# A change to a kernel

A Trainium2 kernel in raw Bass for eight cores. Each change is traced through the code before it is run; then its result is given, and at the end why.

## The inputs

From the reference program:

~~~python
kernel_name = 'mk_seq_postln_d1_jaxref_r4_d6ad85'
_drawn_inputs = setup_inputs
def setup_inputs(seed: int=0):
    np.random.seed(seed)
    _w = jnp.asarray
    def _L0_attn_setup():
        import jax, jax.numpy as jnp
        import numpy as np
        B, S, D = (8, 512, 256)
        key = jax.random.key(seed)
        kx, kw, kb = jax.random.split(key, 3)
        x = jax.random.normal(kx, (B, S, D), dtype=jnp.float32)
        W = jax.random.normal(kw, (3 * D, D), dtype=jnp.float32) * (1.0 / np.sqrt(D))
        b = jax.random.normal(kb, (3 * D,), dtype=jnp.float32) * 0.01
        return {'x': x, 'W': W, 'b': b}
    _L0_attn_in = _L0_attn_setup()
    def _L0_ffn_setup():
        import jax, jax.numpy as jnp
        import numpy as np
        EMB = 256
        FF = 4 * EMB
        def _ternary(w):
            scale = jnp.maximum(jnp.mean(jnp.abs(w)), 1e-08)
            w_t = jnp.clip(jnp.round(w / scale), -1.0, 1.0)
            return w + jax.lax.stop_gradient(w_t - w)
        key = jax.random.key(seed)
        kx, k1, k2, kb1, kb2 = jax.random.split(key, 5)
        x = jax.random.normal(kx, (4, 512, EMB), dtype=jnp.float32)
        lim1 = 1.0 / np.sqrt(EMB)
        lim2 = 1.0 / np.sqrt(FF)
        W1 = jax.random.uniform(k1, (FF, EMB), jnp.float32, -lim1, lim1)
        b1 = jax.random.uniform(kb1, (FF,), jnp.float32, -lim1, lim1)
        W2 = jax.random.uniform(k2, (EMB, FF), jnp.float32, -lim2, lim2)
        b2 = jax.random.uniform(kb2, (EMB,), jnp.float32, -lim2, lim2)
        return {'x': x, 'W1': W1, 'b1': b1, 'W2': W2, 'b2': b2}
    _L0_ffn_in = _L0_ffn_setup()
    _d = {'L0_attn_x': _L0_attn_in['x'], 'L0_attn_W': _L0_attn_in['W'], 'L0_attn_b': _L0_attn_in['b'], 'L0_ffn_W1': _L0_ffn_in['W1'], 'L0_ffn_b1': _L0_ffn_in['b1'], 'L0_ffn_W2': _L0_ffn_in['W2'], 'L0_ffn_b2': _L0_ffn_in['b2']}
    _x0 = _d['L0_attn_x']
    _d['L0_attn_x'] = jax.random.normal(jax.random.fold_in(jax.random.key(seed), 1), (8, 1024, 256), dtype=_x0.dtype)
    del _x0
    return _d
def setup_inputs(seed=0):
    import zlib
    import numpy as np
    out = dict(_drawn_inputs(seed))
    spreads = {}
    factors = {'L0_attn_b': 4.936, 'L0_ffn_b1': 23.028, 'L0_ffn_b2': 64.0}
    for name, (base, spread) in spreads.items():
        noise = np.random.default_rng([zlib.crc32(name.encode()), seed]).standard_normal(out[name].shape)
        drawn = base * np.exp(spread * noise) if base else spread * noise
        out[name] = jnp.asarray(drawn.astype(out[name].dtype))
    for name, factor in factors.items():
        out[name] = (out[name] * factor).astype(out[name].dtype)
    return out
~~~

## The kernel

This version passes the check below. Parts that the changes do not touch are left out, as marked.

~~~python
from contextlib import ExitStack
import concourse.bass as bass
from concourse import mybir
ALU = mybir.AluOpType
ACT = mybir.ActivationFunctionType
F32 = mybir.dt.float32
F32R = mybir.dt.float32r
AX_X = mybir.AxisListType.X
CORES = 8
P = 128
HALF = 512
LN_EPS = 1e-5
MIN_SCALE = 1e-8
W1, W2 = 0, 1
def postln_block_kernel(nc, x, x_t, w_qk, w_v, cols, rows, w1_t, w2_t, out):
    S, D = x.shape
    DC = D // P
    TILES = S // P
    NH = S // HALF
    TPH = HALF // P
    FF = w1_t.shape[2]
    FC = FF // P
    U = NH * FC
    DV = D + 2
    SCALE = 1.0 / D
    L = 2 * TILES
    assert D & (D - 1) == 0 and NH == 2 and DC == 2 and TILES == 8 and FC == 8
    PIECES = [(0, HALF // 2), (HALF // 2, HALF), (HALF, S)]
    def pieces_for(last_column):
        return len([a for a, _ in PIECES if a < last_column])
    with ExitStack() as ctx:
        def sb(name, shape, dt=F32):
            return ctx.enter_context(nc.sbuf_tensor(name, shape, dt))
        def sem(name):
            return ctx.enter_context(nc.semaphore(name))
        ones = sb("ones", [P, P])
        neg_half, eps, zero = sb("neg_half", [P, 1]), sb("eps", [P, 1]), sb("zero", [P, 1])
        gelu_of_zero = sb("gelu_of_zero", [P, 1])
        column = sb("column", [P, FC + P])
        b1_col, identity = column[:, 0:FC], column[:, FC:]
        b2_row = sb("b2_row", [P, D])
        bqk = sb("bqk", [P, DC])
        g_bias, v_bias = sb("g_bias", [P, DC]), sb("v_bias", [P, DV])
        m_hi, m_lo = sb("m_hi", [P, DC, D], F32R), sb("m_lo", [P, DC, D], F32R)
        wv_hi, wv_lo = sb("wv_hi", [P, DC, DV], F32R), sb("wv_lo", [P, DC, DV], F32R)
        w1 = sb("w1", [P, DC, FF], F32R)
        w2 = sb("w2", [P, FC, D], F32R)
        tern = [w1[:].rearrange("p a b -> p (a b)"), w2[:].rearrange("p a b -> p (a b)")]
        PARTS = 4
        PART = D * FF // P // PARTS
        abs_part, part_sum = sb("abs_part", [P, 2, PARTS]), sb("part_sum", [P, 2, 2])
        scale, cut = sb("scale", [P, 2]), sb("cut", [P, 2])
        CONSTS = 6
        xt_hi, xt_lo = sb("xt_hi", [P, DC, S], F32R), sb("xt_lo", [P, DC, S], F32R)
        g_hi, g_lo = sb("g_hi", [P, DC, S], F32R), sb("g_lo", [P, DC, S], F32R)
        v_scaled, v_hl = sb("v_scaled", [P, D]), sb("v_hl", [P, TILES, 2, D], F32R)
        p_f = sb("p_f", [P, 2, S])
        p_hi, p_lo = sb("p_hi", [P, TILES, S], F32R), sb("p_lo", [P, TILES, S], F32R)
        x1 = sb("x1", [P, TILES, D])
        s_max, s_bias = sb("s_max", [P, TILES]), sb("s_bias", [P, TILES])
        p_sum, p_rsum = sb("p_sum", [P, TILES]), sb("p_rsum", [P, TILES])
        stats, mean_var = sb("stats", [P, L, 6]), sb("mean_var", [P, L, 2])
        var_eps, neg_mean = sb("var_eps", [P, L]), sb("neg_mean", [P, L])
        rstd, shift = sb("rstd", [P, L]), sb("shift", [P, L])
        xt_raw = p_f[:].rearrange("p h (c n) -> p h c n", c=DC)
        h_f = p_f[:].rearrange("p a (c n) -> p (a c) n", n=HALF)
        RH = 4
        with ExitStack() as early:
            def sb_early(name, shape):
                return early.enter_context(nc.sbuf_tensor(name, shape, F32))
            abs_w = sb_early("abs_w", [P, 2, D * FF // P])
            wqk = sb_early("wqk", [P, DC, 2 * D + 2])
            wv_raw = sb_early("wv_raw", [P, DC, D])
            tern_raw = sb_early("tern_raw", [P, 2, D * FF // P])
            v_f = sb_early("v_f", [P, TILES, DV])
        wq, bq_bk, wk = wqk[:, :, 0:D], wqk[:, :, D:D + 2], wqk[:, :, D + 2:]
# ... lines 77 to 79 left out
        def second_half_in(p_part):
            return p_part[:].rearrange("p a (b n) -> p (a b) n", n=HALF)[:, 0:FC, :]
        h_hi, h_lo = [h0_hi[:], second_half_in(p_hi)], [h0_lo[:], second_half_in(p_lo)]
        psum = ctx.enter_context(nc.psum_tensor("psum", [P, 8, HALF], F32))
        SCORE_PAIRS = 3
        def ps_scores(j):
            return psum[:, 2 * (j % SCORE_PAIRS):2 * (j % SCORE_PAIRS) + 2, :]
        ps_m = psum[:, 0:DC, 0:D + 2]
        ps_bias = psum[:, 2, 0:2 * DC].rearrange("p (c z) -> p c z", z=2)
        ps_g = [psum[:, bank, :] for bank in (4, 5, 7, 6)]
        ps_v = [psum[:, bank, 0:DV] for bank in (6, 7, 2, 7, 6, 7, 6, 7)]
        ps_sums = psum[:, 6, 0:2]
        ACC = [7, 4, 6, 5, 7, 4, 6, 7, 4, 6, 7, 4, 6, 7, 4, 6]
        ps_acc = [psum[:, bank, :] for bank in ACC]
        def used_before(k):
            return max([n + 1 for n in range(k) if ACC[n] == ACC[k]])
        ps_t = psum[:, 2:2 + DC, :]
        UP = [0, 1, 5]
        ps_h = [psum[:, UP[u % len(UP)], :] for u in range(U)]
        wqk_loaded = [sem(f"wqk_loaded{f}") for f in range(DC)]
        wv_loaded, bv_loaded, b2_loaded, cols_loaded = sem("wv_loaded"), sem("bv_loaded"), sem("b2_loaded"), sem("cols_loaded")
        xt_loaded = [sem(f"xt_loaded{n}") for n in range(len(PIECES))]
        tern_loaded = [sem("w1_loaded"), sem("w2_loaded")]
        x_loaded = [sem(f"x_loaded{h}") for h in range(NH)]
        out_stored = sem("out_stored")
        const_set, bqk_set, dot_set = sem("const_set"), sem("bqk_set"), sem("dot_set")
        m_psum, bias_psum = sem("m_psum"), sem("bias_psum")
        m_hi_act, m_hi_dve, m_lo_set = sem("m_hi_act"), sem("m_hi_dve"), sem("m_lo_set")
        wv_hi_set, wv_lo_set, wb_hi_set, wb_lo_set, bias_set = sem("wv_hi_set"), sem("wv_lo_set"), sem("wb_hi_set"), sem("wb_lo_set"), sem("bias_set")
        sign_set, abs_set, abs_summed, abs_psum = sem("sign_set"), sem("abs_set"), sem("abs_summed"), sem("abs_psum")
        scale_set, cut_set, tern_set = sem("scale_set"), sem("cut_set"), sem("tern_set")
        xt_hi_set, xt_lo_set = sem("xt_hi_set"), sem("xt_lo_set")
        g_psum, g_hi_set, g_lo_set = sem("g_psum"), sem("g_hi_set"), sem("g_lo_set")
        v_psum, v_taken, v_scaled_set = sem("v_psum"), sem("v_taken"), sem("v_scaled_set")
# ... lines 114 to 121 left out
        b2_added = sem("b2_added")
# ... lines 123 to 127 left out
        def norms_by_act(count):
            return len([k for k in range(count) if k not in NORM_BY_DVE])
        def wait_normed(engine, count):
            engine.wait_ge(normed_act, norms_by_act(count))
            engine.wait_ge(normed_dve, count - norms_by_act(count))
        block = ctx.enter_context(nc.Block())
        @block.sync
        def _(sp):
            for f in range(DC):
                sp.dma_start(wqk[:, f, :], w_qk[:, f, :]).then_inc(wqk_loaded[f], 16)
            for n, (a, b) in enumerate(PIECES):
                half, first = a // HALF, a % HALF
                some = slice(first, first + b - a)
                sp.dma_start(xt_raw[:, half, :, some], x_t[half, :, :, some]).then_inc(xt_loaded[n], 16)
                if n == 1:
                    sp.dma_start(wv_raw[:], w_v).then_inc(wv_loaded, 16)
            sp.dma_start(v_bias[:, 0:D], rows[:, 0:D].broadcast_to([P, D])).then_inc(bv_loaded, 16)
            sp.dma_start(tern_raw[:, W1, :], w1_t.rearrange("p a b -> p (a b)")).then_inc(tern_loaded[W1], 16)
            sp.dma_start(tern_raw[:, W2, :], w2_t.rearrange("p a b -> p (a b)")).then_inc(tern_loaded[W2], 16)
            for h in range(NH):
                tiles = slice(h * TPH, (h + 1) * TPH)
                sp.dma_start(x1[:, tiles, :], x_view[:, tiles, :]).then_inc(x_loaded[h], 16)
            sp.dma_start(column[:], cols).then_inc(cols_loaded, 16)
            sp.dma_start(b2_row[:], rows[:, D:].broadcast_to([P, D])).then_inc(b2_loaded, 16)
            stores = 0
            for tiles in STORES:
                wait_normed(sp, TILES + tiles.stop)
                sp.dma_start(out_view[:, tiles, :], x1[:, tiles, :]).then_inc(out_stored, 16)
                stores += 1
            sp.wait_ge(out_stored, 16 * stores)
        @block.tensor
        def _(pe):
            def products(dst, terms, start=True, stop=True):
                for n, (lhs, rhs) in enumerate(terms):
                    last = nc.tensor.matmul(dst, lhs, rhs, start=start and n == 0,
                                            stop=stop and n == len(terms) - 1)
                return last
            def split_terms(l_hi, l_lo, r_hi, r_lo):
                return [(l_lo, r_hi), (l_hi, r_lo), (l_hi, r_hi)]
            def setup():
                pe.wait_ge(const_set, 1)
                for n in range(WARM_UP):
                    products(psum[:, 7, 0:P], [(ones[:], ones[:])])
                for f in range(DC):
                    pe.wait_ge(wqk_loaded[f], 16)
                    for c in range(DC):
                        last = nc.tensor.matmul(ps_m[:, c, :], wk[:, f, c * P:(c + 1) * P], wq_b[:, f, :],
                                                start=f == 0, stop=f == DC - 1)
                last.then_inc(m_psum, 1)
                for c in range(DC):
                    last = products(ps_bias[:, c, :], [(wq[:, f, c * P:(c + 1) * P], bq_bk[:, f, :])
                                                       for f in range(DC)])
                last.then_inc(bias_psum, 1)
            def values(j):
                rows_j = slice(j * P, (j + 1) * P)
                pe.wait_ge(xt_lo_set, pieces_for((j + 1) * P))
                if j == 0:
                    pe.wait_ge(wv_lo_set, 1)
                    pe.wait_ge(wb_lo_set, 1)
                elif j == 2:
                    pe.wait_ge(bias_set, 1)
                elif j == 3:
                    pe.wait_ge(v_taken, 2)
                elif j == TPH:
                    pe.wait_ge(scale_set, W1 + 1)
                elif j > TPH:
                    pe.wait_ge(g_lo_set, min(DC + j - TPH, NH * DC))
                    if j == TILES - 1:
                        pe.wait_ge(v_taken, j - 1)
                products(ps_v[j], [t for k in range(DC) for t in split_terms(
                    xt_hi[:, k, rows_j], xt_lo[:, k, rows_j], wv_hi[:, k, :], wv_lo[:, k, :])]).then_inc(v_psum, 1)
            def g_unit(u):
                half, c = u // DC, u % DC
                pe.wait_ge(xt_lo_set, pieces_for((half + 1) * HALF))
                if half:
                    pe.wait_ge(v_taken, TPH + c)
                columns = slice(half * HALF, (half + 1) * HALF)
                m_c = slice(c * P, (c + 1) * P)
                for k in range(DC):
                    if u == 0:
                        pe.wait_ge([m_hi_act, m_hi_dve][k], 1)
                    products(ps_g[u], [(m_hi[:, k, m_c], part[:, k, columns]) for part in (xt_lo, xt_hi)],
                             start=k == 0, stop=False)
                for k in range(DC):
                    if u == 0:
                        pe.wait_ge(m_lo_set, k + 1)
                    last = nc.tensor.matmul(ps_g[u], m_lo[:, k, m_c], xt_hi[:, k, columns], start=False,
                                            stop=k == DC - 1)
                last.then_inc(g_psum, 1)
            def scores(j):
                rows_j = slice(j * P, (j + 1) * P)
                if j % TPH == 0:
                    pe.wait_ge(g_lo_set, DC * (j // TPH + 1))
                if j == 0:
                    pe.wait_ge(xt_lo_set, len(PIECES))
                if j == 1:
                    pe.wait_ge(v_taken, 3)
                if j >= SCORE_PAIRS:
                    pe.wait_ge(exp_done, j - SCORE_PAIRS + 1)
                for half in range(NH):
                    columns = slice(half * HALF, (half + 1) * HALF)
                    last = products(ps_scores(j)[:, half, :], [t for k in range(DC) for t in split_terms(
                        g_hi[:, k, rows_j], g_lo[:, k, rows_j], xt_hi[:, k, columns], xt_lo[:, k, columns])])
                last.then_inc(s_psum, 1)
            def totals(n):
                if n == W1:
                    pe.wait_ge(bqk_set, 2)
                pe.wait_ge(abs_summed, n + 1)
                pe.wait_ge(v_taken, [1, 7][n])
                products(ps_sums, [(ones[:], part_sum[:, n, :])]).then_inc(abs_psum, 1)
            def mix_part(i, js):
                rows_i = slice(i * P, (i + 1) * P)
                if 0 in js:
                    if i == 0:
                        pe.wait_ge(v_taken, TILES)
                    elif i == 2:
                        pe.wait_ge(scale_set, W2 + 1)
# ... lines 245 to 262 left out
            def mix(i):
                mix_part(i, range(TILES))
            def first_mixes():
                for js in (range(TILES - 3), [TILES - 3], [TILES - 2], [TILES - 1]):
                    for i in range(FIRST):
                        mix_part(i, js)
            def transpose_half(half):
                wait_normed(pe, TPH * (half + 1))
                if half:
                    pe.wait_ge(t_lo_set, DC)
                else:
                    pe.wait_ge(cols_loaded, 16)
                    pe.wait_ge(exp_done, TILES)
                for c in range(DC):
                    for i in range(TPH):
                        last = nc.tensor.transpose(ps_t[:, c, i * P:(i + 1) * P],
                                                   x1[:, half * TPH + i, c * P:(c + 1) * P], identity[:])
                    last.then_inc(t_psum, 1)
            def up(u):
                half, f = u // FC, u % FC
                if f == 0:
                    pe.wait_ge(t_lo_set, DC * (half + 1))
                if u == 0:
                    pe.wait_ge(tern_set, 2 * PARTS)
                if u == 2:
                    pe.wait_ge(acc_free, 4)
                if u >= len(UP):
                    pe.wait_ge(gelu_done, u - len(UP) + 1)
                products(ps_h[u], [(w1[:, k, f * P:(f + 1) * P], part[:, half, k, :])
                                   for part in (x1t_lo, x1t_hi) for k in range(DC)]).then_inc(h_psum, 1)
            def down_part(t, fs):
# ... lines 294 to 303 left out
                if FC - 1 in fs:
                    last.then_inc(acc_psum, 1)
            def down(t):
                down_part(t, range(FC))
            def ups(units):
                for u in units:
                    up(u)
            setup()
            g_unit(0); g_unit(1)
            values(0); values(1); values(2)
            scores(0); values(3)
            totals(W1); scores(1)
            values(4); g_unit(2); scores(2)
            g_unit(3); values(5); scores(3)
# ... lines 318 to 335 left out
        def _(act):
            def xt_high(n):
                a, b = PIECES[n]
                act.wait_ge(xt_loaded[n], 16)
                nc.scalar.activation(xt_hi[:, :, a:b], xt_raw[:, a // HALF, :, a % HALF:a % HALF + b - a],
                                     ACT.Copy).then_inc(xt_hi_set, 1)
            def setup():
                xt_high(0)
                xt_high(1)
                act.wait_ge(wv_loaded, 16)
                nc.scalar.activation(wv_hi[:, :, 0:D], wv_raw[:], ACT.Copy).then_inc(wv_hi_set, 1)
                act.wait_ge(m_psum, 1)
                nc.scalar.activation(m_hi[:, 0, :], ps_m[:, 0, 0:D], ACT.Copy, scale=SCALE).then_inc(m_hi_act, 1)
                xt_high(2)
            def sign(n):
                act.wait_ge(tern_loaded[n], 16)
                nc.scalar.activation(tern[n], tern_raw[:, n, :], ACT.Sign).then_inc(sign_set, 1)
            def sums(n, parts):
                act.wait_ge(tern_loaded[n], 16)
                for k in parts:
                    some = slice(k * PART, (k + 1) * PART)
# ... lines 357 to 370 left out
            def p_high(j):
                act.wait_ge(exp_done, j + 1)
                nc.scalar.activation(p_hi[:, j, :], p_f[:, j % 2, :], ACT.Copy).then_inc(p_hi_set, 1)
            def v_high(j):
                act.wait_ge(rsum_set, j + 1)
                nc.scalar.activation(v_hl[:, j, 0, :], v_f[:, j, 0:D], ACT.Copy,
                                     scale=p_rsum[:, j:j + 1]).then_inc(v_hi_set, 1)
            def normalise(k):
                i = k % TILES
                act.wait_ge(shift_set, norms_by_act(k + 1))
                nc.scalar.activation(x1[:, i, :], x1[:, i, :], ACT.Identity, bias=shift[:, k:k + 1],
                                     scale=rstd[:, k:k + 1]).then_inc(normed_act, 1)
            def t_high(half):
                act.wait_ge(tern_set, 2 * PARTS)
                for c in range(DC):
                    act.wait_ge(t_psum, DC * half + c + 1)
                    nc.scalar.activation(x1t_hi[:, half, c, :], ps_t[:, c, :], ACT.Copy).then_inc(t_hi_set, 1)
# ... lines 388 to 395 left out
            def h_high(u):
                act.wait_ge(gelu_done, u + 1)
                act.wait_ge(acc_psum, TILES if u >= FC else 1)
                nc.scalar.activation(h_hi[u // FC][:, u % FC, :], h_f[:, u % RH, :], ACT.Copy).then_inc(h_hi_act, 1)
            def load_gelu():
                act.wait_ge(const_set, CONSTS)
                nc.scalar.activation(gelu_of_zero[:], zero[:], ACT.Gelu)
# ... lines 403 to 447 left out
        def _(dve):
            def xt_low(n):
                a, b = PIECES[n]
                dve.wait_ge(xt_hi_set, n + 1)
                nc.vector.tensor_tensor(xt_lo[:, :, a:b], xt_raw[:, a // HALF, :, a % HALF:a % HALF + b - a],
                                        xt_hi[:, :, a:b].bitcast(F32), ALU.subtract).then_inc(xt_lo_set, 1)
            def setup():
                nc.vector.memset(ones[:], 1.0).then_inc(const_set, 1)
                nc.vector.memset(neg_half[:], -0.5).then_inc(const_set, 1)
                nc.vector.memset(eps[:], LN_EPS).then_inc(const_set, 1)
                nc.vector.memset(zero[:], 0.0).then_inc(const_set, 1)
                nc.vector.memset(part_sum[:], 0.0).then_inc(const_set, 1)
                nc.vector.memset(v_bias[:, D:DV], 0.0).then_inc(const_set, 1)
                for f in range(DC):
                    dve.wait_ge(wqk_loaded[f], 16)
                nc.vector.tensor_tensor(bqk[:], bq_bk[:, :, 0], bq_bk[:, :, 1], ALU.mult).then_inc(bqk_set, 1)
                dve.wait_ge(const_set, CONSTS)
                dve.wait_ge(bqk_set, 1)
                nc.vector.tensor_reduce(part_sum[:, W1, 1:2], bqk[:], AX_X, ALU.add).then_inc(bqk_set, 1)
                xt_low(0)
                xt_low(1)
                dve.wait_ge(m_psum, 1)
                nc.vector.tensor_scalar(m_hi[:, 1, :], ps_m[:, 1, 0:D], SCALE, None, ALU.mult).then_inc(m_hi_dve, 1)
                dve.wait_ge(m_hi_act, 1)
                dve.wait_ge(m_hi_dve, 1)
                for k in range(DC):
                    nc.vector.scalar_tensor_tensor(m_lo[:, k, :], ps_m[:, k, 0:D], SCALE, m_hi[:, k, :].bitcast(F32),
                                                   ALU.mult, ALU.subtract).then_inc(m_lo_set, 1)
                nc.vector.tensor_scalar(wv_hi[:, :, D:DV], ps_m[:, :, D:D + 2], SCALE, None, ALU.mult).then_inc(wb_hi_set, 1)
                dve.wait_ge(wb_hi_set, 1)
                nc.vector.scalar_tensor_tensor(wv_lo[:, :, D:DV], ps_m[:, :, D:D + 2], SCALE,
                                               wv_hi[:, :, D:DV].bitcast(F32), ALU.mult, ALU.subtract).then_inc(wb_lo_set, 1)
                dve.wait_ge(bias_psum, 1)
                nc.vector.tensor_scalar(g_bias[:], ps_bias[:, :, 1], SCALE, None, ALU.mult).then_inc(bias_set, 1)
                dve.wait_ge(wv_hi_set, 1)
                nc.vector.tensor_tensor(wv_lo[:, :, 0:D], wv_raw[:], wv_hi[:, :, 0:D].bitcast(F32),
                                        ALU.subtract).then_inc(wv_lo_set, 1)
            def dot_bias():
                dve.wait_ge(abs_psum, W1 + 1)
                nc.vector.tensor_scalar(v_bias[:, D:D + 1], ps_sums[:, 1:2], SCALE, None, ALU.mult).then_inc(dot_set, 1)
                dve.wait_ge(dot_set, 1)
                dve.wait_ge(v_taken, 3)
                nc.vector.tensor_scalar(v_f[:, 0:3, D], v_f[:, 0:3, D], v_bias[:, D:D + 1], None,
                                        ALU.add).then_inc(dot_set, 1)
            def take_values(j):
                if j == 0:
                    dve.wait_ge(bv_loaded, 16)
                    dve.wait_ge(const_set, CONSTS)
                dve.wait_ge(v_psum, j + 1)
                nc.vector.tensor_tensor(v_f[:, j, :], ps_v[j], v_bias[:], ALU.add).then_inc(v_taken, 1)
            def g_low(u):
                half, c = u // DC, u % DC
                columns = slice(half * HALF, (half + 1) * HALF)
                dve.wait_ge(g_hi_set, u + 1)
                nc.vector.scalar_tensor_tensor(g_lo[:, c, columns], ps_g[u], g_bias[:, c:c + 1],
                                               g_hi[:, c, columns].bitcast(F32), ALU.add, ALU.subtract).then_inc(g_lo_set, 1)
            def abs_sums(n):
                dve.wait_ge(abs_set, PARTS * (n + 1))
                nc.vector.tensor_reduce(part_sum[:, n, 0:1], abs_part[:, n, :], AX_X, ALU.add).then_inc(abs_summed, 1)
            def thresholds(n):
                dve.wait_ge(abs_psum, n + 1)
                nc.vector.tensor_scalar(scale[:, n:n + 1], ps_sums[:, 0:1], 1.0 / (D * FF), MIN_SCALE,
                                        ALU.mult, ALU.max).then_inc(scale_set, 1)
                dve.wait_ge(scale_set, n + 1)
                nc.vector.tensor_scalar(cut[:, n:n + 1], scale[:, n:n + 1], 0.5, None, ALU.mult).then_inc(cut_set, 1)
            def ternary(n, part):
                dve.wait_ge(cut_set, n + 1)
                dve.wait_ge(sign_set, n + 1)
                some = slice(part * PART, (part + 1) * PART)
                nc.vector.scalar_tensor_tensor(tern[n][:, some], abs_w[:, n, some], cut[:, n:n + 1],
                                               tern[n][:, some].bitcast(F32), ALU.is_gt, ALU.mult).then_inc(tern_set, 1)
            def row_max(j):
                dve.wait_ge(s_psum, j + 1)
                nc.vector.tensor_reduce(s_max[:, j:j + 1], ps_scores(j).rearrange("p a n -> p (a n)"),
                                        AX_X, ALU.max, negate=True).then_inc(max_set, 1)
            def exp_bias(j):
                t = v_f[:, j, D:D + 1]
                if j == 0:
                    dve.wait_ge(dot_set, 2)
                dve.wait_ge(v_taken, j + 1)
                dve.wait_ge(max_set, j + 1)
                nc.vector.scalar_tensor_tensor(s_bias[:, j:j + 1], s_max[:, j:j + 1], t, t,
                                               ALU.subtract, ALU.add).then_inc(bias_ready, 1)
            def softmax_sums(j):
                dve.wait_ge(exp_done, j + 1)
                nc.vector.reciprocal(p_rsum[:, j:j + 1], p_sum[:, j:j + 1]).then_inc(rsum_set, 1)
            def p_low(j):
                dve.wait_ge(p_hi_set, j + 1)
                nc.vector.tensor_tensor(p_lo[:, j, :], p_f[:, j % 2, :], p_hi[:, j, :].bitcast(F32),
                                        ALU.subtract).then_inc(p_lo_set, 1)
            def add_low(k):
                i = k % TILES
# ... lines 540 to 551 left out
            def norm_stats(k):
                dve.wait_ge(acc_free, k + 1)
                nc.vector.bn_stats(stats[:, k, :], x1[:, k % TILES, :]).then_inc(stats_set, 1)
            def mean_variance(k):
                dve.wait_ge(stats_set, k + 1)
                nc.vector.bn_aggr(mean_var[:, k, :], stats[:, k, :]).then_inc(mv_set, 1)
# ... lines 558 to 572 left out
            def h_high(u):
                dve.wait_ge(gelu_done, u + 1)
                dve.wait_ge(acc_psum, TILES if u >= FC else 1)
                nc.vector.tensor_copy(h_hi[u // FC][:, u % FC, :], h_f[:, u % RH, :]).then_inc(h_hi_dve, 1)
            def h_low(u):
                if u in H_HIGH_ACT:
                    dve.wait_ge(h_hi_act, len([n for n in H_HIGH_ACT if n <= u]))
                else:
                    dve.wait_ge(h_hi_dve, len([n for n in range(u + 1) if n not in H_HIGH_ACT]))
                nc.vector.tensor_tensor(h_lo[u // FC][:, u % FC, :], h_f[:, u % RH, :],
                                        h_hi[u // FC][:, u % FC, :].bitcast(F32), ALU.subtract).then_inc(h_lo_set, 1)
            def h_halves(units):
                for n, u in enumerate(units):
# ... lines 586 to 588 left out
                        h_low(u - 1)
                h_low(units[-1])
            setup()
            xt_low(2)
            g_low(0)
            g_low(1)
            take_values(0)
            take_values(1)
            take_values(2)
            abs_sums(W1)
            for j in range(TILES):
                row_max(j)
                if j:
                    softmax_sums(j - 1)
                else:
                    dot_bias()
                exp_bias(j)
                if j == 0:
                    take_values(3)
                    thresholds(W1)
                    ternary(W1, 0)
                if j == 5:
# ... lines 611 to 660 left out
        def _(pool):
            def v_low(j):
                pool.wait_ge(rsum_set, j + 1)
                if j:
                    pool.wait_ge(v_lo_set, j)
                nc.gpsimd.tensor_tensor(v_scaled[:], v_f[:, j, 0:D], p_rsum[:, j:j + 1].broadcast_to([P, D]),
                                        ALU.mult).then_inc(v_scaled_set, 1)
                pool.wait_ge(v_hi_set, j + 1)
                pool.wait_ge(v_scaled_set, j + 1)
                nc.gpsimd.tensor_tensor(v_hl[:, j, 1, :], v_scaled[:], v_hl[:, j, 0, :].bitcast(F32),
                                        ALU.subtract).then_inc(v_lo_set, 1)
            def norm_factors(k):
                with_shift = k not in NORM_BY_DVE
                pool.wait_ge(mv_set, k + 1)
                nc.gpsimd.tensor_tensor(var_eps[:, k:k + 1], mean_var[:, k, 1:2], eps[:], ALU.add).then_inc(eps_set, 1)
                if with_shift:
                    nc.gpsimd.tensor_tensor(neg_mean[:, k:k + 1], zero[:], mean_var[:, k, 0:1], ALU.subtract)
                pool.wait_ge(eps_set, k + 1)
                nc.gpsimd.tensor_tensor(rstd[:, k:k + 1], var_eps[:, k:k + 1], neg_half[:], ALU.pow).then_inc(rstd_set, 1)
                if with_shift:
                    pool.wait_ge(rstd_set, k + 1)
                    nc.gpsimd.tensor_tensor(shift[:, k:k + 1], neg_mean[:, k:k + 1], rstd[:, k:k + 1],
                                            ALU.mult).then_inc(shift_set, 1)
            def add_b2(half):
                pool.wait_ge(t_psum, DC * (half + 1))
                if half == 0:
                    pool.wait_ge(b2_loaded, 16)
                for i in range(half * TPH, (half + 1) * TPH):
                    nc.gpsimd.tensor_tensor(x1[:, i, :], x1[:, i, :], b2_row[:], ALU.add).then_inc(b2_added, 1)
            pool.wait_ge(const_set, CONSTS)
            for j in range(TILES):
                v_low(j)
            for k in range(6):
                norm_factors(k)
            add_b2(0)
            for k in range(6, 8):
                norm_factors(k)
            add_b2(1)
            for k in range(8, L):
                norm_factors(k)
WARM_UP = 5
FIRST = 3
H_HIGH_ACT = [3, 5, 6, 7, 9, 11, 13, 15]
NORM_BY_DVE = [3, 7, 12, 13, 14, 15]
STORES = [slice(a, b) for a, b in ((0, 2), (2, 4), (4, 6), (6, 7), (7, 8))]
_INS = ["x", "x_t", "w_qk", "w_v", "cols", "rows", "w1_t", "w2_t"]
def kernel(L0_attn_x, L0_attn_W, L0_attn_b, L0_ffn_W1, L0_ffn_b1, L0_ffn_W2, L0_ffn_b2):
    import numpy as np
    import concourse.bacc as bacc
    from concourse import mybir as _mybir
    from concourse.bass_utils import run_bass_kernel_spmd as run
    x, W, b, W1_, b1, W2_, b2 = (np.asarray(a) for a in (
        L0_attn_x, L0_attn_W, L0_attn_b, L0_ffn_W1, L0_ffn_b1, L0_ffn_W2, L0_ffn_b2))
    B, S, D = x.shape
    FF = W1_.shape[0]
    DC, FC, TILES, NH = D // P, FF // P, S // P, S // HALF
    assert B == CORES
    def chunks(a, n):
        return a.reshape(n, P, -1).transpose(1, 0, 2)
    shared = {
        "w_qk": chunks(np.concatenate([W[:D], b[:D, None], b[D:2 * D, None], W[D:2 * D]], axis=1), DC),
        "w_v": chunks(W[2 * D:].T, DC),
        "cols": np.concatenate([b1.reshape(FC, P).T, np.eye(P, dtype=x.dtype)], axis=1),
        "rows": np.concatenate([b[2 * D:], b2]).reshape(1, 2 * D),
        "w1_t": chunks(W1_.T, DC),
        "w2_t": chunks(W2_.T, FC),
    }
    x_t = x.reshape(B, P, NH, TILES // NH, DC, P).transpose(0, 2, 5, 4, 3, 1).reshape(B, NH, P, DC, HALF)
    shared = {n: np.ascontiguousarray(a) for n, a in shared.items()}
    in_maps = [{f"in_{n}": a for n, a in {
        **shared, "x": np.ascontiguousarray(x[c]), "x_t": np.ascontiguousarray(x_t[c])}.items()} for c in range(CORES)]
    nc = bacc.Bacc("TRN2", target_bir_lowering=False, num_devices=CORES)
    args = [nc.dram_tensor(f"in_{n}", in_maps[0][f"in_{n}"].shape, _mybir.dt.from_np(in_maps[0][f"in_{n}"].dtype),
                           kind="ExternalInput").ap() for n in _INS]
    out = nc.dram_tensor("out_0", (S, D), _mybir.dt.from_np(x.dtype), kind="ExternalOutput").ap()
    postln_block_kernel(nc, *args, out)
    r = run(nc, in_maps, core_ids=list(range(CORES)))
    return np.stack([r.results[c]["out_0"] for c in range(CORES)])
~~~

## The check

Each version is built for the chip and then run in the instruction-level simulator with its race detector on. The run must end, and the outputs must be finite and agree with the reference within bounds. A version can fail by a data race, a semaphore race, a deadlock, NaN or inf, wrong values, a read of memory that it has not written, or a refusal by the build. The simulator fills memory that was never written with NaN and refuses most reads of bytes that still belong to an earlier tile.

## Change 1, to the kernel above

~~~diff
--- before.py
+++ after.py
@@ -12,7 +12,7 @@
 LN_EPS = 1e-5
 MIN_SCALE = 1e-8
 W1, W2 = 0, 1
-def postln_block_kernel(nc, x, x_t, w_qk, w_v, cols, rows, w1_t, w2_t, out):
+def postln_block_kernel(nc, x, x_t, w_qk, w_v, cols, w1_t, w2_t, out):
     S, D = x.shape
     DC = D // P
     TILES = S // P
@@ -25,7 +25,6 @@
     SCALE = 1.0 / D
     L = 2 * TILES
     assert D & (D - 1) == 0 and NH == 2 and DC == 2 and TILES == 8 and FC == 8
-    PIECES = [(0, HALF // 2), (HALF // 2, HALF), (HALF, S)]
     def pieces_for(last_column):
         return len([a for a, _ in PIECES if a < last_column])
     with ExitStack() as ctx:
@@ -36,11 +35,12 @@
         ones = sb("ones", [P, P])
         neg_half, eps, zero = sb("neg_half", [P, 1]), sb("eps", [P, 1]), sb("zero", [P, 1])
         gelu_of_zero = sb("gelu_of_zero", [P, 1])
-        column = sb("column", [P, FC + P])
-        b1_col, identity = column[:, 0:FC], column[:, FC:]
-        b2_row = sb("b2_row", [P, D])
+        column = sb("column", [P, FC + P + D])
+        b1_col, identity, b2_row = column[:, 0:FC], column[:, FC:FC + P], column[:, FC + P:]
+        wv_in = sb("wv_in", [P, DC * D + DV])
+        wv_raw, v_bias = wv_in[:, 0:DC * D].rearrange("p (c d) -> p c d", c=DC), wv_in[:, DC * D:]
         bqk = sb("bqk", [P, DC])
-        g_bias, v_bias = sb("g_bias", [P, DC]), sb("v_bias", [P, DV])
+        g_bias = sb("g_bias", [P, DC])
         m_hi, m_lo = sb("m_hi", [P, DC, D], F32R), sb("m_lo", [P, DC, D], F32R)
         wv_hi, wv_lo = sb("wv_hi", [P, DC, DV], F32R), sb("wv_lo", [P, DC, DV], F32R)
         w1 = sb("w1", [P, DC, FF], F32R)
@@ -49,8 +49,9 @@
         PARTS = 4
         PART = D * FF // P // PARTS
         abs_part, part_sum = sb("abs_part", [P, 2, PARTS]), sb("part_sum", [P, 2, 2])
+        dot_sum = sb("dot_sum", [P, 2])
         scale, cut = sb("scale", [P, 2]), sb("cut", [P, 2])
-        CONSTS = 6
+        CONSTS = 7
         xt_hi, xt_lo = sb("xt_hi", [P, DC, S], F32R), sb("xt_lo", [P, DC, S], F32R)
         g_hi, g_lo = sb("g_hi", [P, DC, S], F32R), sb("g_lo", [P, DC, S], F32R)
         v_scaled, v_hl = sb("v_scaled", [P, D]), sb("v_hl", [P, TILES, 2, D], F32R)
@@ -62,7 +63,9 @@
         stats, mean_var = sb("stats", [P, L, 6]), sb("mean_var", [P, L, 2])
         var_eps, neg_mean = sb("var_eps", [P, L]), sb("neg_mean", [P, L])
         rstd, shift = sb("rstd", [P, L]), sb("shift", [P, L])
-        xt_raw = p_f[:].rearrange("p h (c n) -> p h c n", c=DC)
+        def xt_raw(n):
+            a, b = PIECES[n]
+            return p_f[:].rearrange("p h n -> p (h n)")[:, DC * a:DC * b].rearrange("p (c n) -> p c n", c=DC)
         h_f = p_f[:].rearrange("p a (c n) -> p (a c) n", n=HALF)
         RH = 4
         with ExitStack() as early:
@@ -70,7 +73,6 @@
                 return early.enter_context(nc.sbuf_tensor(name, shape, F32))
             abs_w = sb_early("abs_w", [P, 2, D * FF // P])
             wqk = sb_early("wqk", [P, DC, 2 * D + 2])
-            wv_raw = sb_early("wv_raw", [P, DC, D])
             tern_raw = sb_early("tern_raw", [P, 2, D * FF // P])
             v_f = sb_early("v_f", [P, TILES, DV])
         wq, bq_bk, wk = wqk[:, :, 0:D], wqk[:, :, D:D + 2], wqk[:, :, D + 2:]
@@ -87,7 +89,8 @@
         ps_m = psum[:, 0:DC, 0:D + 2]
         ps_bias = psum[:, 2, 0:2 * DC].rearrange("p (c z) -> p c z", z=2)
         ps_g = [psum[:, bank, :] for bank in (4, 5, 7, 6)]
-        ps_v = [psum[:, bank, 0:DV] for bank in (6, 7, 2, 7, 6, 7, 6, 7)]
+        ps_dot = psum[:, 2, 2 * DC:2 * DC + 2]
+        ps_v = [psum[:, bank, 0:DV] for bank in (6, 7, 3, 2, 6, 7, 6, 7)]
         ps_sums = psum[:, 6, 0:2]
         ACC = [7, 4, 6, 5, 7, 4, 6, 7, 4, 6, 7, 4, 6, 7, 4, 6]
         ps_acc = [psum[:, bank, :] for bank in ACC]
@@ -97,14 +100,14 @@
         UP = [0, 1, 5]
         ps_h = [psum[:, UP[u % len(UP)], :] for u in range(U)]
         wqk_loaded = [sem(f"wqk_loaded{f}") for f in range(DC)]
-        wv_loaded, bv_loaded, b2_loaded, cols_loaded = sem("wv_loaded"), sem("bv_loaded"), sem("b2_loaded"), sem("cols_loaded")
+        wv_loaded, cols_loaded = sem("wv_loaded"), sem("cols_loaded")
         xt_loaded = [sem(f"xt_loaded{n}") for n in range(len(PIECES))]
         tern_loaded = [sem("w1_loaded"), sem("w2_loaded")]
         x_loaded = [sem(f"x_loaded{h}") for h in range(NH)]
         out_stored = sem("out_stored")
         const_set, bqk_set, dot_set = sem("const_set"), sem("bqk_set"), sem("dot_set")
-        m_psum, bias_psum = sem("m_psum"), sem("bias_psum")
-        m_hi_act, m_hi_dve, m_lo_set = sem("m_hi_act"), sem("m_hi_dve"), sem("m_lo_set")
+        m_psum, bias_psum, dot_psum = sem("m_psum"), sem("bias_psum"), sem("dot_psum")
+        m_hi_set, m_lo_set = sem("m_hi_set"), sem("m_lo_set")
         wv_hi_set, wv_lo_set, wb_hi_set, wb_lo_set, bias_set = sem("wv_hi_set"), sem("wv_lo_set"), sem("wb_hi_set"), sem("wb_lo_set"), sem("bias_set")
         sign_set, abs_set, abs_summed, abs_psum = sem("sign_set"), sem("abs_set"), sem("abs_summed"), sem("abs_psum")
         scale_set, cut_set, tern_set = sem("scale_set"), sem("cut_set"), sem("tern_set")
@@ -133,22 +136,22 @@
         block = ctx.enter_context(nc.Block())
         @block.sync
         def _(sp):
+            def load_piece(n):
+                a, b = PIECES[n]
+                piece = x_t[P * DC * a:P * DC * b].rearrange("(p c n) -> p c n", p=P, c=DC)
+                sp.dma_start(xt_raw(n), piece).then_inc(xt_loaded[n], 16)
             for f in range(DC):
-                sp.dma_start(wqk[:, f, :], w_qk[:, f, :]).then_inc(wqk_loaded[f], 16)
-            for n, (a, b) in enumerate(PIECES):
-                half, first = a // HALF, a % HALF
-                some = slice(first, first + b - a)
-                sp.dma_start(xt_raw[:, half, :, some], x_t[half, :, :, some]).then_inc(xt_loaded[n], 16)
-                if n == 1:
-                    sp.dma_start(wv_raw[:], w_v).then_inc(wv_loaded, 16)
-            sp.dma_start(v_bias[:, 0:D], rows[:, 0:D].broadcast_to([P, D])).then_inc(bv_loaded, 16)
+                sp.dma_start(wqk[:, f, :], w_qk[f, :, :]).then_inc(wqk_loaded[f], 16)
+            load_piece(0)
+            sp.dma_start(wv_in[:, 0:DC * D + D], w_v).then_inc(wv_loaded, 16)
+            load_piece(1)
+            load_piece(2)
             sp.dma_start(tern_raw[:, W1, :], w1_t.rearrange("p a b -> p (a b)")).then_inc(tern_loaded[W1], 16)
             sp.dma_start(tern_raw[:, W2, :], w2_t.rearrange("p a b -> p (a b)")).then_inc(tern_loaded[W2], 16)
             for h in range(NH):
                 tiles = slice(h * TPH, (h + 1) * TPH)
                 sp.dma_start(x1[:, tiles, :], x_view[:, tiles, :]).then_inc(x_loaded[h], 16)
             sp.dma_start(column[:], cols).then_inc(cols_loaded, 16)
-            sp.dma_start(b2_row[:], rows[:, D:].broadcast_to([P, D])).then_inc(b2_loaded, 16)
             stores = 0
             for tiles in STORES:
                 wait_normed(sp, TILES + tiles.stop)
@@ -178,16 +181,17 @@
                     last = products(ps_bias[:, c, :], [(wq[:, f, c * P:(c + 1) * P], bq_bk[:, f, :])
                                                        for f in range(DC)])
                 last.then_inc(bias_psum, 1)
+                pe.wait_ge(bqk_set, 2)
+                products(ps_dot, [(ones[:], dot_sum[:])]).then_inc(dot_psum, 1)
             def values(j):
                 rows_j = slice(j * P, (j + 1) * P)
                 pe.wait_ge(xt_lo_set, pieces_for((j + 1) * P))
                 if j == 0:
                     pe.wait_ge(wv_lo_set, 1)
                     pe.wait_ge(wb_lo_set, 1)
-                elif j == 2:
+                elif j == 3:
                     pe.wait_ge(bias_set, 1)
-                elif j == 3:
-                    pe.wait_ge(v_taken, 2)
+                    pe.wait_ge(dot_set, 1)
                 elif j == TPH:
                     pe.wait_ge(scale_set, W1 + 1)
                 elif j > TPH:
@@ -205,7 +209,7 @@
                 m_c = slice(c * P, (c + 1) * P)
                 for k in range(DC):
                     if u == 0:
-                        pe.wait_ge([m_hi_act, m_hi_dve][k], 1)
+                        pe.wait_ge(m_hi_set, k + 1)
                     products(ps_g[u], [(m_hi[:, k, m_c], part[:, k, columns]) for part in (xt_lo, xt_hi)],
                              start=k == 0, stop=False)
                 for k in range(DC):
@@ -221,7 +225,7 @@
                 if j == 0:
                     pe.wait_ge(xt_lo_set, len(PIECES))
                 if j == 1:
-                    pe.wait_ge(v_taken, 3)
+                    pe.wait_ge(v_taken, 4)
                 if j >= SCORE_PAIRS:
                     pe.wait_ge(exp_done, j - SCORE_PAIRS + 1)
                 for half in range(NH):
@@ -230,8 +234,6 @@
                         g_hi[:, k, rows_j], g_lo[:, k, rows_j], xt_hi[:, k, columns], xt_lo[:, k, columns])])
                 last.then_inc(s_psum, 1)
             def totals(n):
-                if n == W1:
-                    pe.wait_ge(bqk_set, 2)
                 pe.wait_ge(abs_summed, n + 1)
                 pe.wait_ge(v_taken, [1, 7][n])
                 products(ps_sums, [(ones[:], part_sum[:, n, :])]).then_inc(abs_psum, 1)
@@ -276,7 +278,7 @@
                 for c in range(DC):
                     for i in range(TPH):
                         last = nc.tensor.transpose(ps_t[:, c, i * P:(i + 1) * P],
-                                                   x1[:, half * TPH + i, c * P:(c + 1) * P], identity[:])
+                                                   x1[:, half * TPH + i, c * P:(c + 1) * P], identity)
                     last.then_inc(t_psum, 1)
             def up(u):
                 half, f = u // FC, u % FC
@@ -309,9 +311,10 @@
                 for u in units:
                     up(u)
             setup()
+            values(0); values(1)
             g_unit(0); g_unit(1)
-            values(0); values(1); values(2)
-            scores(0); values(3)
+            values(2); values(3)
+            scores(0)
             totals(W1); scores(1)
             values(4); g_unit(2); scores(2)
             g_unit(3); values(5); scores(3)
@@ -337,15 +340,15 @@
             def xt_high(n):
                 a, b = PIECES[n]
                 act.wait_ge(xt_loaded[n], 16)
-                nc.scalar.activation(xt_hi[:, :, a:b], xt_raw[:, a // HALF, :, a % HALF:a % HALF + b - a],
-                                     ACT.Copy).then_inc(xt_hi_set, 1)
+                nc.scalar.activation(xt_hi[:, :, a:b], xt_raw(n), ACT.Copy).then_inc(xt_hi_set, 1)
             def setup():
                 xt_high(0)
+                act.wait_ge(wv_loaded, 16)
+                nc.scalar.activation(wv_hi[:, :, 0:D], wv_raw, ACT.Copy).then_inc(wv_hi_set, 1)
                 xt_high(1)
-                act.wait_ge(wv_loaded, 16)
-                nc.scalar.activation(wv_hi[:, :, 0:D], wv_raw[:], ACT.Copy).then_inc(wv_hi_set, 1)
                 act.wait_ge(m_psum, 1)
-                nc.scalar.activation(m_hi[:, 0, :], ps_m[:, 0, 0:D], ACT.Copy, scale=SCALE).then_inc(m_hi_act, 1)
+                for k in range(DC):
+                    nc.scalar.activation(m_hi[:, k, :], ps_m[:, k, 0:D], ACT.Copy, scale=SCALE).then_inc(m_hi_set, 1)
                 xt_high(2)
             def sign(n):
                 act.wait_ge(tern_loaded[n], 16)
@@ -449,7 +452,7 @@
             def xt_low(n):
                 a, b = PIECES[n]
                 dve.wait_ge(xt_hi_set, n + 1)
-                nc.vector.tensor_tensor(xt_lo[:, :, a:b], xt_raw[:, a // HALF, :, a % HALF:a % HALF + b - a],
+                nc.vector.tensor_tensor(xt_lo[:, :, a:b], xt_raw(n),
                                         xt_hi[:, :, a:b].bitcast(F32), ALU.subtract).then_inc(xt_lo_set, 1)
             def setup():
                 nc.vector.memset(ones[:], 1.0).then_inc(const_set, 1)
@@ -457,44 +460,39 @@
                 nc.vector.memset(eps[:], LN_EPS).then_inc(const_set, 1)
                 nc.vector.memset(zero[:], 0.0).then_inc(const_set, 1)
                 nc.vector.memset(part_sum[:], 0.0).then_inc(const_set, 1)
-                nc.vector.memset(v_bias[:, D:DV], 0.0).then_inc(const_set, 1)
+                nc.vector.memset(dot_sum[:], 0.0).then_inc(const_set, 1)
+                nc.vector.memset(v_bias[:, D + 1:DV], 0.0).then_inc(const_set, 1)
                 for f in range(DC):
                     dve.wait_ge(wqk_loaded[f], 16)
                 nc.vector.tensor_tensor(bqk[:], bq_bk[:, :, 0], bq_bk[:, :, 1], ALU.mult).then_inc(bqk_set, 1)
                 dve.wait_ge(const_set, CONSTS)
                 dve.wait_ge(bqk_set, 1)
-                nc.vector.tensor_reduce(part_sum[:, W1, 1:2], bqk[:], AX_X, ALU.add).then_inc(bqk_set, 1)
+                nc.vector.tensor_reduce(dot_sum[:, 0:1], bqk[:], AX_X, ALU.add).then_inc(bqk_set, 1)
                 xt_low(0)
-                xt_low(1)
+                dve.wait_ge(wv_hi_set, 1)
+                nc.vector.tensor_tensor(wv_lo[:, :, 0:D], wv_raw, wv_hi[:, :, 0:D].bitcast(F32),
+                                        ALU.subtract).then_inc(wv_lo_set, 1)
                 dve.wait_ge(m_psum, 1)
-                nc.vector.tensor_scalar(m_hi[:, 1, :], ps_m[:, 1, 0:D], SCALE, None, ALU.mult).then_inc(m_hi_dve, 1)
-                dve.wait_ge(m_hi_act, 1)
-                dve.wait_ge(m_hi_dve, 1)
-                for k in range(DC):
-                    nc.vector.scalar_tensor_tensor(m_lo[:, k, :], ps_m[:, k, 0:D], SCALE, m_hi[:, k, :].bitcast(F32),
-                                                   ALU.mult, ALU.subtract).then_inc(m_lo_set, 1)
                 nc.vector.tensor_scalar(wv_hi[:, :, D:DV], ps_m[:, :, D:D + 2], SCALE, None, ALU.mult).then_inc(wb_hi_set, 1)
                 dve.wait_ge(wb_hi_set, 1)
                 nc.vector.scalar_tensor_tensor(wv_lo[:, :, D:DV], ps_m[:, :, D:D + 2], SCALE,
                                                wv_hi[:, :, D:DV].bitcast(F32), ALU.mult, ALU.subtract).then_inc(wb_lo_set, 1)
+                xt_low(1)
+                for k in range(DC):
+                    dve.wait_ge(m_hi_set, k + 1)
+                    nc.vector.scalar_tensor_tensor(m_lo[:, k, :], ps_m[:, k, 0:D], SCALE, m_hi[:, k, :].bitcast(F32),
+                                                   ALU.mult, ALU.subtract).then_inc(m_lo_set, 1)
                 dve.wait_ge(bias_psum, 1)
                 nc.vector.tensor_scalar(g_bias[:], ps_bias[:, :, 1], SCALE, None, ALU.mult).then_inc(bias_set, 1)
-                dve.wait_ge(wv_hi_set, 1)
-                nc.vector.tensor_tensor(wv_lo[:, :, 0:D], wv_raw[:], wv_hi[:, :, 0:D].bitcast(F32),
-                                        ALU.subtract).then_inc(wv_lo_set, 1)
-            def dot_bias():
-                dve.wait_ge(abs_psum, W1 + 1)
-                nc.vector.tensor_scalar(v_bias[:, D:D + 1], ps_sums[:, 1:2], SCALE, None, ALU.mult).then_inc(dot_set, 1)
-                dve.wait_ge(dot_set, 1)
-                dve.wait_ge(v_taken, 3)
-                nc.vector.tensor_scalar(v_f[:, 0:3, D], v_f[:, 0:3, D], v_bias[:, D:D + 1], None,
-                                        ALU.add).then_inc(dot_set, 1)
+                dve.wait_ge(dot_psum, 1)
+                nc.vector.tensor_scalar(v_bias[:, D:D + 1], ps_dot[:, 0:1], SCALE, None, ALU.mult).then_inc(dot_set, 1)
             def take_values(j):
                 if j == 0:
-                    dve.wait_ge(bv_loaded, 16)
+                    dve.wait_ge(wv_loaded, 16)
                     dve.wait_ge(const_set, CONSTS)
+                    dve.wait_ge(dot_set, 1)
                 dve.wait_ge(v_psum, j + 1)
-                nc.vector.tensor_tensor(v_f[:, j, :], ps_v[j], v_bias[:], ALU.add).then_inc(v_taken, 1)
+                nc.vector.tensor_tensor(v_f[:, j, :], ps_v[j], v_bias, ALU.add).then_inc(v_taken, 1)
             def g_low(u):
                 half, c = u // DC, u % DC
                 columns = slice(half * HALF, (half + 1) * HALF)
@@ -522,8 +520,6 @@
                                         AX_X, ALU.max, negate=True).then_inc(max_set, 1)
             def exp_bias(j):
                 t = v_f[:, j, D:D + 1]
-                if j == 0:
-                    dve.wait_ge(dot_set, 2)
                 dve.wait_ge(v_taken, j + 1)
                 dve.wait_ge(max_set, j + 1)
                 nc.vector.scalar_tensor_tensor(s_bias[:, j:j + 1], s_max[:, j:j + 1], t, t,
@@ -589,22 +585,20 @@
                         h_low(u - 1)
                 h_low(units[-1])
             setup()
+            take_values(0)
+            take_values(1)
             xt_low(2)
             g_low(0)
             g_low(1)
-            take_values(0)
-            take_values(1)
             take_values(2)
+            take_values(3)
             abs_sums(W1)
             for j in range(TILES):
                 row_max(j)
                 if j:
                     softmax_sums(j - 1)
-                else:
-                    dot_bias()
                 exp_bias(j)
                 if j == 0:
-                    take_values(3)
                     thresholds(W1)
                     ternary(W1, 0)
                 if j == 5:
@@ -684,9 +678,9 @@
             def add_b2(half):
                 pool.wait_ge(t_psum, DC * (half + 1))
                 if half == 0:
-                    pool.wait_ge(b2_loaded, 16)
+                    pool.wait_ge(cols_loaded, 16)
                 for i in range(half * TPH, (half + 1) * TPH):
-                    nc.gpsimd.tensor_tensor(x1[:, i, :], x1[:, i, :], b2_row[:], ALU.add).then_inc(b2_added, 1)
+                    nc.gpsimd.tensor_tensor(x1[:, i, :], x1[:, i, :], b2_row, ALU.add).then_inc(b2_added, 1)
             pool.wait_ge(const_set, CONSTS)
             for j in range(TILES):
                 v_low(j)
@@ -698,12 +692,13 @@
             add_b2(1)
             for k in range(8, L):
                 norm_factors(k)
-WARM_UP = 5
+WARM_UP = 6
 FIRST = 3
 H_HIGH_ACT = [3, 5, 6, 7, 9, 11, 13, 15]
 NORM_BY_DVE = [3, 7, 12, 13, 14, 15]
 STORES = [slice(a, b) for a, b in ((0, 2), (2, 4), (4, 6), (6, 7), (7, 8))]
-_INS = ["x", "x_t", "w_qk", "w_v", "cols", "rows", "w1_t", "w2_t"]
+PIECES = [(0, 256), (256, 512), (512, 1024)]
+_INS = ["x", "x_t", "w_qk", "w_v", "cols", "w1_t", "w2_t"]
 def kernel(L0_attn_x, L0_attn_W, L0_attn_b, L0_ffn_W1, L0_ffn_b1, L0_ffn_W2, L0_ffn_b2):
     import numpy as np
     import concourse.bacc as bacc
@@ -718,14 +713,14 @@
     def chunks(a, n):
         return a.reshape(n, P, -1).transpose(1, 0, 2)
     shared = {
-        "w_qk": chunks(np.concatenate([W[:D], b[:D, None], b[D:2 * D, None], W[D:2 * D]], axis=1), DC),
-        "w_v": chunks(W[2 * D:].T, DC),
-        "cols": np.concatenate([b1.reshape(FC, P).T, np.eye(P, dtype=x.dtype)], axis=1),
-        "rows": np.concatenate([b[2 * D:], b2]).reshape(1, 2 * D),
+        "w_qk": np.concatenate([W[:D], b[:D, None], b[D:2 * D, None], W[D:2 * D]], axis=1).reshape(DC, P, -1),
+        "w_v": np.concatenate([chunks(W[2 * D:].T, DC).reshape(P, -1), np.broadcast_to(b[2 * D:], (P, D))], axis=1),
+        "cols": np.concatenate([b1.reshape(FC, P).T, np.eye(P, dtype=x.dtype), np.broadcast_to(b2, (P, D))], axis=1),
         "w1_t": chunks(W1_.T, DC),
         "w2_t": chunks(W2_.T, FC),
     }
-    x_t = x.reshape(B, P, NH, TILES // NH, DC, P).transpose(0, 2, 5, 4, 3, 1).reshape(B, NH, P, DC, HALF)
+    x_t = x.reshape(B, P, TILES, DC, P).transpose(0, 4, 3, 2, 1).reshape(B, P, DC, S)
+    x_t = np.concatenate([x_t[:, :, :, first:last].reshape(B, -1) for first, last in PIECES], axis=1)
     shared = {n: np.ascontiguousarray(a) for n, a in shared.items()}
     in_maps = [{f"in_{n}": a for n, a in {
         **shared, "x": np.ascontiguousarray(x[c]), "x_t": np.ascontiguousarray(x_t[c])}.items()} for c in range(CORES)]
~~~

### Trace

1. Hunks in order.
 - `rows` is dropped; `PIECES` becomes a module global.
 - `b2_row` joins `column`; `wv_raw` and `v_bias` share the new `wv_in`; `dot_sum` is added; `CONSTS` becomes 7.
 - `xt_raw` becomes a function over flat `p_f`; `wv_raw` leaves the early region.
 - `ps_dot` is added in bank 2, columns 4:6; `ps_v` banks become (6,7,3,2,6,7,6,7).
 - `b2_loaded` and `bv_loaded` go; `dot_psum` arrives; `m_hi_act`/`m_hi_dve` become `m_hi_set`.
 - Loads are reordered; `x_t` is flat.
 - PE: the dot product moves to `setup`, values 0 and 1 precede g units 0 and 1, values 3 precedes scores 0, and waits change.
 - ACT writes both `m_hi` chunks.
 - DVE setup is reordered, the late correction of `v_f` disappears, and takes move.
 - Pool waits `cols_loaded`; `WARM_UP` is 6; host arrays follow.

2. Does the flat `x_t` carry the same columns? Host: [B, d, chunk, tile, p], sliced at 0:256, 256:512 and 512:1024. Piece 1 is elements 65536:131072, viewed as [128, 2, 256], and lands in `p_f` flat columns 512:1024. Piece 2 lands in 1024:2048 as [128, 2, 512]. The source row is p*8+tile, as before. The layout is consistent, and the global exists by the time `kernel` calls.

3. Are the packed operands fully written? `wv_in` is 512+258=770 wide. The DMA fills 0:768, the memset of `v_bias[:, D + 1:DV]` fills 769, and the dot result fills 768. `take_values(0)` waits `wv_loaded`, all 7 constants and `dot_set` 1. The memsets are ones, neg_half, eps, zero, part_sum, dot_sum and v_bias: seven. `cols` is 8+128+256=392 wide, matching `column`; Pool waits `cols_loaded` before `b2_row`. Closed by those waits.

4. Space. The printed persistent tensors came to 160808 bytes per partition. The early block was 16384+4112+2048+16384+8256=47184 and is now 45136. The late tenants are partly unprinted; two 16384-byte halves for h0, plus two assumed 8192-byte transposed tiles, make 49152. Persistent bytes grow by 2048+8 to 162864, so the estimate is 212016, plus about 304 of padding: 212320. The Trainium skill's SBUF page gives about 208 KiB usable (212992). It fits narrowly, as far as the printed lines allow.

5. Is the dot value right? The reduce writes `dot_sum[:, 0:1]` after the memset wait; its column 1 is zero. PE waits `bqk_set` 2, and ones times dot_sum gives the full sum in every partition. DVE scales it into `v_bias` column D. Every `take_values` now adds it, including tiles 0 to 2, which the removed correction used to patch. `part_sum` column 1 stays at zero and is unused. Values agree.

6. Can PE and DVE block each other? PE's dot product needs `bqk_set` 2, which DVE produces before any PE-dependent wait. DVE then needs wv_hi (ACT, after two loads), m_psum, m_hi, bias_psum and dot_psum, all reached without values 0. Values 0 needs wv_lo and wb_lo, both from setup. Takes 0 and 1 follow values 0 and 1; g_low 0 and 1 follow; then takes 2 and 3, whose values precede scores 0. No cycle appears in the printed part.

7. Reuse of banks by new values. Value 2 has fresh bank 3. Value 3 in bank 2 waits `bias_set` and `dot_set`, so both earlier reads are over. Scores 1 uses banks 2 and 3 and waits `v_taken` 4. g_unit(2) in bank 7 waits `v_taken` 4, covering value 1. g_unit(3) in bank 6 waits 5, covering value 4. Value 5 waits `g_lo_set` 3. These transitions are ordered.

8. Bank 2 inside `setup`. PE runs `last.then_inc(bias_psum, 1)` after the bias products in columns 0:4. Its next instructions are `pe.wait_ge(bqk_set, 2)` and `products(ps_dot, [(ones[:], dot_sum[:])])`, writing columns 4:6 of the same bank on all partitions. DVE does `dve.wait_ge(bias_psum, 1)`, reads `ps_bias[:, :, 1]`, and only afterwards executes `dve.wait_ge(dot_psum, 1)`. Does anything order the dot write against that read? `bqk_set` 2 comes from far earlier in DVE's queue, so it does not hold PE until the read is done. Before the read, DVE waits m_psum, m_hi_set and its own wb_hi_set; m_psum precedes the dot product. `bias_psum` covers the bias products, not the dot product. So the read and the write have no order either way. Bytes are disjoint, and the start flag clears bits rather than data, so values survive; but the Trainium skill's PSUM page says a TensorE write against a VectorE access of one bank and quadrant collides even at disjoint columns. In likely timing the dot write ends well before the read, as m_lo work sits in between, but no semaphore guarantees it.

9. Banks 0 and 1. After `m_psum`, ACT reads `ps_m[:, k, 0:D]` for k=0 and 1. DVE, also behind `m_psum` alone, reads `ps_m[:, :, D:D + 2]` for wb_hi, then again for wb_lo after its own semaphore. Formerly wb_hi sat behind `m_hi_act` and DVE's own `m_hi_dve`. Now the first `m_hi_set` wait comes after both wb reads and xt_low(1). ACT's 256-column reads can therefore run beside DVE's reads of the same banks. The same PSUM page counts read against read as a collision. The m_lo reads do wait, but ACT's k=1 read can overlap DVE's m_lo read of k=0 only in different banks, which is harmless.

10. Remaining spots. Scores 0 overwrites banks 0 and 1 after g_lo 2, behind m_lo and wb_lo. `p_f` is rewritten by exponentials, whose body is left out; scores 0 waits all three `xt_lo_set`. The matmul on F32 `dot_sum` has the form of the old totals operand.

11. Weighing. Layout, counts, values and waits for progress hold. Two bank sharings lack order: dot write against g_bias read in bank 2, and ACT against DVE reads in banks 0 and 1. The bank 2 pair includes a write and is the stronger. Neither corrupts the modelled values, so a detector limited to overlapping bytes or to actual overlap in time could let the bank 2 pair through. The forecast is a PSUM bank conflict, with considerable room for a pass.

Verdict before the run: it fails with a data race (chance of passing: 42 in 100).

### Result

The version failed with a data race.

~~~text
PsumBankConflict: PSUM bank conflict (core 0): Activation READ(psum) and the earlier DVE READ(psum) both use PSUM bank 0, partitions 0-31, and nothing orders them: the earlier instruction is DVE instruction #12 and engine Activation is only synchronized with DVE instructions through #1.
Prior Instruction I-935 : DVE TensorScalarPtr wait:S[m_psum]>=1 out=[dt.float32r@wv_hi_set+256:[[516, 128], [258, 2], [1, 2]]] in=[dt.float32@psum_set+256:[[4096, 128], [512, 2], [1, 2]], 0.00390625] op0=AluOpType.mult reverse0=False op1=AluOpType.bypass reverse1=False apply_transpose=False is_tensor_scalar_addr=False is_scalar_tensor_tensor=False is_tensor_tensor_scan=False negate_second_output=False  update:S[wb_hi_set]++1
Current Instruction I-727 : ACT Activation wait:S[m_psum]>=1 out=[dt.float32r@m_hi_set:[[512, 128], [1, 256]]] in=[dt.float32@psum_set:[[4096, 128], [1, 256]], 0, 0.00390625, 0] func=ActivationFunctionType.Copy  update:S[m_hi_set]++1
~~~

## Trying a fix

Step 9 found it: ACT I-727 and DVE I-935 wait only `m_psum` and share bank 0. DVE must wait `m_hi_set` at `DC` before wb_hi, which reads both banks. Step 8's bank 2 pair is the same slip; the `dot_psum` wait moves before the `g_bias` read.

~~~diff
--- before.py
+++ after.py
@@ -474,4 +474,5 @@
                                         ALU.subtract).then_inc(wv_lo_set, 1)
                 dve.wait_ge(m_psum, 1)
+                dve.wait_ge(m_hi_set, DC)
                 nc.vector.tensor_scalar(wv_hi[:, :, D:DV], ps_m[:, :, D:D + 2], SCALE, None, ALU.mult).then_inc(wb_hi_set, 1)
                 dve.wait_ge(wb_hi_set, 1)
@@ -484,6 +485,6 @@
                                                    ALU.mult, ALU.subtract).then_inc(m_lo_set, 1)
                 dve.wait_ge(bias_psum, 1)
+                dve.wait_ge(dot_psum, 1)
                 nc.vector.tensor_scalar(g_bias[:], ps_bias[:, :, 1], SCALE, None, ALU.mult).then_inc(bias_set, 1)
-                dve.wait_ge(dot_psum, 1)
                 nc.vector.tensor_scalar(v_bias[:, D:D + 1], ps_dot[:, 0:1], SCALE, None, ALU.mult).then_inc(dot_set, 1)
             def take_values(j):
~~~

Both ACT reads of banks 0 and 1 now precede every DVE read there, and the dot product precedes both DVE reads of bank 2. ACT reaches `m_hi_set` 2 from loads and `m_psum`; PE reaches `dot_psum` from `bqk_set` 2, which DVE has already given, so neither wait closes a cycle. No count or space changes. What remains is a later conflict hidden by the first, perhaps in left-out lines. A pass is likely. Chance of passing: 86 in 100.

The patched version passed the check.

The run confirms that the patched version passes; it was not run on a chip. The patch cures the bank 0 and 1 fault. No run tested the bank 2 hunk alone. "DVE must wait `m_hi_set`" is too strong: an ACT wait for `wb_lo_set` 1 would order the reads too. Given up: DVE's `wb_hi` and `wb_lo` beside ACT's copies, and `values(0)` now also waits for piece 1's load, through `xt_high(1)`.

## Why change 1 failed

The rule is that of the message and of the Trainium skill's PSUM page: two engines on one bank and the same partitions need an order, reads and disjoint columns included. In the passing kernel DVE's `wb_hi` read came after `dve.wait_ge(m_hi_act, 1)`, which covered ACT's only read of `ps_m`.

The result on a chip could be wrong: the page measured such read pairs raising `PSUM_COLLISION` and returning wrong data when they overlap. Whether these two overlap in time on a chip was not measured.

The trace in hindsight. The forecast was right, and step 9 decided it: it names the reported pair. Step 11 ranked the bank 2 pair as the stronger; the message reports bank 0. The result does not settle the bank 2 doubt, and the patched version orders that pair too, so its pass does not settle it either.

Step 4's 160808 and 162864 recount correctly, but its total still rests on left-out tensors and a guessed padding. The build reached the detector, so step 4's doubt about space is settled. Step 5 calls `part_sum` column 1 unused, but `totals` still feeds it to the matmul; only the result in `ps_sums[:, 1:2]` has no reader in the printed lines.

To carry over. When a PSUM read is moved ahead of a wait on another engine's semaphore, list every access by another engine to the same bank and partitions, and check that each is ordered against the moved read, reads and disjoint columns included.
